# A change to a kernel

A Trainium2 kernel in Tile for eight cores. Each change is traced through the code before it is run; then its result is given, and at the end why.

## The inputs

From the reference program:

~~~python
kernel_name = 'mk_xattn_ffn_d1_seqx_r2_4e6b3f'
~~~

The reference program's inputs, by name, type and shape, before any split over the cores:

~~~text
x: bfloat16 [16, 512, 512]
ctx_1024: bfloat16 [16, 512, 512]
L0_ffn_w_gate: bfloat16 [1408, 512]
L0_ffn_w_up: bfloat16 [1408, 512]
L0_ffn_w_down: bfloat16 [512, 1408]
~~~

## The kernel

This version passes the check below. Parts that the changes do not touch are left out, as marked.

~~~python
import contextlib
import ml_dtypes
import numpy as np
import concourse.bass as bass
import concourse.tile as tile
from concourse import mybir
from concourse.kernels.custom_comms.mesh import tile_mesh_allgather_device
F32 = mybir.dt.float32
BF = mybir.dt.bfloat16
I32 = mybir.dt.int32
U16 = mybir.dt.uint16
I16 = mybir.dt.int16
ALU = mybir.AluOpType
AF = mybir.ActivationFunctionType
AX = mybir.AxisListType
GROUPS = [list(range(8))]
BIG = 1.0e30
NOGO = 1000.0
S = 32
W = 16
LG = 3
NT = 303
HR = 304
RP = W + 1
BP = 2 * W + 2
PAD = LG * (S - 1)
DROWS = PAD + HR + LG
QROWS = S * (DROWS - LG)
MPAD = LG * S
MROWS = MPAD + NT + LG
UP = NT - 256
VROWS = UP + PAD + 4
HEAD = 3 * LG
LAST_SLOTS = 28
LATE = 12
EARLY = NT - LATE * LG
KEY = 2.0 ** 22
GRIDK = 2.0 ** 22 + 1
SIXTH = float(np.float32(1 / 6.0))
TIEDOWN = 1.0 + 2.0 ** -21
ISH = 176
EDGES = [(e, LG - 1 - e) for e in range(LG)] + [(e, LG - e) for e in range(LG)]
def input_shard_spec():
    m = ("core_a", "core_b", "hbm")
    return {
        "x": (m, None, None),
        "ctx_1024": (m, None, None),
        "L0_ffn_w_gate": (m, None),
        "L0_ffn_w_up": (m, None),
        "L0_ffn_w_down": (None, m),
    }
class Tables:
    def __init__(self):
        self.parts, self.at, self.n = [], {}, 0
    def add(self, name, arr):
        a = np.zeros((128, arr.shape[1]), np.float32)
        a[: arr.shape[0]] = arr
        self.parts.append(a)
        self.at[name] = (self.n, arr.shape[1])
        self.n += arr.shape[1]
def make_tables():
# ... lines 62 to 98 left out
    return t
def keep_warm(nc, ps, ident, m, n):
    for i in range(n):
        nc.tensor.matmul(ps[:, 0:m.shape[1]], ident, m, start=True, stop=True)
class Plan:
    def __init__(self):
        self.ops = []
    def add(self, eng, dur, fn, reads=(), writes=(), late=0.0):
        self.ops.append((eng, dur, fn, tuple(reads), tuple(writes), late))
    def emit(self, crit=False):
        n = len(self.ops)
        deps = [set() for _ in range(n)]
# ... lines 111 to 144 left out
def pool_quant(nc, pool, x, nb, out, P, tag, gi):
    x3 = x.rearrange("p (n k) -> p n k", k=16)
    n = nb * 16
    am = pool.tile([P, nb], F32, name=tag + "am" + str(gi))
    for o in range(0, nb, 4):
        yield lambda o=o: nc.vector.tensor_reduce(out=am[:, o:o + 4], in_=x3[:, o:o + 4, :], axis=AX.X, op=ALU.max, apply_absolute_value=True)
    sc = pool.tile([P, nb], F32, name=tag + "sc" + str(gi))
    rs = pool.tile([P, nb], F32, name=tag + "rs" + str(gi))
    y = pool.tile([P, n], F32, name=tag + "y")
    m = pool.tile([P, n], F32, name=tag + "m")
# ... lines 155 to 165 left out
def load_weights(tc, nc, ins, wp, every, mine, wps, ident, single):
    NG, ND = 128 * 704, 88 * 1024
    gu = wp.tile([88, 4, 512], BF, name="gu")
    nc.sync.dma_start(out=gu[:, 0:2, :], in_=ins["L0_ffn_w_gate"][:, :].rearrange("(t p) d -> p t d", p=88))
    nc.sync.dma_start(out=gu[:, 2:4, :], in_=ins["L0_ffn_w_up"][:, :].rearrange("(t p) d -> p t d", p=88))
    dn = wp.tile([128, 4, ISH], BF, name="dn")
    nc.sync.dma_start(out=dn[:], in_=ins["L0_ffn_w_down"][:, :].rearrange("(t p) d -> p t d", p=128))
    guq = wp.tile([88, 4, 512], BF, name="guq")
    dnq = wp.tile([128, 4 * ISH], BF, name="dnq")
    for gi in range(2):
        yield from pool_quant(nc, wp, gu[:, 2 * gi:2 * gi + 2, :].rearrange("p a b -> p (a b)"), 64, guq[:, 2 * gi:2 * gi + 2, :].rearrange("p a b -> p (a b)"), 88, "w", gi)
    yield from pool_quant(nc, wp, dn[:].rearrange("p a b -> p (a b)"), 44, dnq[:], 128, "w", 2)
    mg = [wp.tile([128, 4, ISH], BF, name=f"mg{i}") for i in range(2)]
    md = wp.tile([88, 2, 512], BF, name="md")
    for gi in range(2):
        for t in range(2):
            ps = wps.tile([128, 4, 88], BF, name="wpsg")
            for kt in range(4):
                nc.tensor.transpose(ps[:, kt, :], guq[:, 2 * gi + t, 128 * kt:128 * kt + 128], ident[0:88, 0:88])
            nc.scalar.copy(mg[gi][:, :, 88 * t:88 * t + 88], ps[:])
    for t in range(2):
        ps = wps.tile([88, 512], BF, name="wpsg")
        for kt in range(4):
            o = kt * ISH + 88 * t
            nc.tensor.transpose(ps[:, 128 * kt:128 * kt + 128], dnq[:, o:o + 88], ident)
        nc.scalar.copy(md[:, t, :], ps[:])
    for gi in range(2):
        nc.gpsimd.dma_start(out=mine[0][0, gi * NG:(gi + 1) * NG].rearrange("(p f) -> p f", p=128), in_=mg[gi][:].rearrange("p a b -> p (a b)"))
    nc.gpsimd.dma_start(out=mine[1][0, :].rearrange("(t p d) -> p t d", p=88, t=2), in_=md[:])
    for m, e in zip(mine, every):
        if single:
            for r in range(8):
                nc.gpsimd.dma_start(out=e[r:r + 1, :], in_=m[:, :])
        else:
            tile_mesh_allgather_device(tc, e[:, :].flatten(), m[:, :].flatten(), replica_groups=GROUPS)
def fetch_weights(nc, every, WG, WU, WD):
    NG = 128 * 704
    for r in range(8):
        for gi, w in ((0, WG), (1, WU)):
            nc.sync.dma_start(out=w[:, :, ISH * r:ISH * r + ISH], in_=every[0][r, gi * NG:(gi + 1) * NG].rearrange("(p a b) -> p a b", p=128, a=4))
    nc.sync.dma_start(out=WD[:], in_=every[1][:, :].flatten().rearrange("(t p d) -> p t d", p=128, d=512))
def dtw(tc, nc, C, ident, load, xn, cn, MT, MuB, ML, cr, weights, late):
    with tc.tile_pool(name="wt", bufs=1) as wt, tc.tile_pool(name="ddram", bufs=1, space=bass.MemoryType.DRAM) as dd:
        T = wt.tile([128, NT, BP], I16, name="T")
        cell = wt.tile([128, 1], F32, name="cell")
        Md = dd.tile([1, (3 * S * (MROWS - LG) + S * MROWS) * W], BF, name="Md")
        Mv = dd.tile([1, 4 * S * (VROWS + LG) * W], BF, name="Mv")
        with tc.tile_pool(name="wave", bufs=1) as wv:
            wave1(tc, nc, wv, dd, C, ident, load, xn, cn, cr, weights, T, cell, Md, Mv)
        late()
        wave2(tc, nc, C, ident, T, cell, Md, Mv, MT, MuB, ML)
def columns(half, lane0, lane1):
    for a, b, p, d in (((0, 4, 28, 1), (4, 32, 0, 1)), ((0, 28, 27, -1), (28, 32, 31, -1)))[half]:
        p += d * (max(a, lane0) - a)
        a, b = max(a, lane0), min(b, lane1)
        if a < b:
            e = p + d * (b - a)
            yield slice(a, b), slice(p, e if e >= 0 else None, d)
def md_rows(Md, u0, n):
    d = Md[:, :]
    return bass.AP(d.tensor, d.offset + (MPAD + u0) * W, [[S * (MROWS - LG) * W, 4], [MROWS * W, S], [1, n * W]])
def mv_rows(Mv, v0, n):
    d = Mv[:, :]
    return bass.AP(d.tensor, d.offset + v0 * W, [[S * (VROWS + LG) * W, 4], [VROWS * W, S], [1, n * W]])
CHUNKS = ((0, 32), (32, 32), (64, 64), (128, 64), (192, 64), (256, 48))
def distances(tc, nc, pre, pps, dps, C, ident, load, xn, cn, U, D, Dd, early, late, blocks):
    V, A, G, P = "dve", "act", "pool", "pe"
    plan = Plan()
    def rows(r0, n):
        d = Dd[:, :]
        return bass.AP(d.tensor, d.offset + (PAD + r0) * RP, [[QROWS * RP, 4], [DROWS * RP, S], [1, n * RP]])
    xT = pre.tile([128, 4, 2, 512], BF, name="xT")
    xR = pre.tile([128, 4, 2, 512], BF, name="xR")
    cT = pre.tile([128, 4, 2, 512], BF, name="cT")
    one = pre.tile([128, 1], BF, name="one")
    ax = pre.tile([128, 8, 16], BF, name="ax")
    ac = pre.tile([128, 8, 16], BF, name="ac")
    axT = pre.tile([16, 2, 512], BF, name="axT")
    axR = pre.tile([16, 2, 512], BF, name="axR")
    acT = pre.tile([16, 2, 512], BF, name="acT")
    st = pre.tile([128, 8, 6], F32, name="st")
    mv = pre.tile([128, 8, 2], F32, name="mv")
    sq = pre.tile([128, 512], F32, name="sq")
    sm = lambda n: pre.tile([128, 8], F32, name=n)
    ve, sd, rstd, bb, sg, ssum, aa, tm, ts, tb, ta = [sm(n) for n in ("ve", "sd", "rstd", "bb", "sg", "ssum", "aa", "tm", "ts", "tb", "ta")]
    px = [pps.tile([128, 2, 512], BF, name=f"px{i}") for i in range(3)]
    mis = pps.tile([128, 64], F32, name="mis")
    SB = pre.tile([128, 16], F32, name="SB")
    rh = pre.tile([128, 2, 8, 16], F32, name="rhm")
    stgs = [pre.tile([128, 64, RP], F32, name=f"stg{i}") for i in range(2)]
    plan.add("dma", 3.4, lambda: load(0), [], ["x0", "id"])
    plan.add("dma", 1.6, lambda: load(1), [], ["c0"])
    plan.add("dma", 1.6, lambda: load(2), [], ["x1"])
# ... lines 259 to 275 left out
                def tp(p=p, src=src, b=b, k2=k2):
                    for k in range(2):
                        for jb in range(4):
                            nc.tensor.transpose(p[:, k, 128 * jb:128 * jb + 128], src[:, 4 * b + jb, 128 * (k2 + k):128 * (k2 + k) + 128], ident)
# ... lines 280 to 295 left out
            def sums(b=b, jb=jb):
                for kt in range(4):
                    nc.tensor.matmul(mis[:, 4 * b + jb:4 * b + jb + 1], cT[:, kt, b, 128 * jb:128 * jb + 128], one[:], start=kt == 0, stop=kt == 3)
# ... lines 299 to 301 left out
    small(V, lambda: nc.vector.tensor_scalar(out=ve[:], in0=mv[:, :, 1], scalar1=1e-5, scalar2=None, op0=ALU.add), mvs, ["ve"])
    small(A, lambda: nc.scalar.activation(out=sd[:], in_=ve[:], func=AF.Sqrt), ["ve"], ["sd"])
    wide = lambda v, k: v.unsqueeze(2).to_broadcast([128, 8, k])
    def part(eng, e, v, key, dst, where, tmp, dk):
        for c0, k in where:
            small(eng, lambda c0=c0, k=k: e.tensor_copy(dst[:, :, c0:c0 + k], wide(v, k)), [key], [f"{dk}{c0}"])
        if tmp is not None:
            c0 = where[0][0]
            small(eng, lambda: e.tensor_tensor(out=tmp[:], in0=v, in1=dst[:, :, c0], op=ALU.subtract), [key, f"{dk}{c0}"], [key + "'"])
# ... lines 311 to 314 left out
    small(V, lambda: nc.vector.scalar_tensor_tensor(out=bb[:], in0=mv[:, :, 1], scalar=-256.0, in1=rstd[:], op0=ALU.mult, op1=ALU.mult), ["rstd"] + mvs, ["bb"])
# ... lines 316 to 328 left out
        plan.add(V, 0.2, lambda back=back, bm=bm: nc.vector.tensor_tensor(out=rh[:, back, :, :], in0=bm.unsqueeze(1).to_broadcast([128, 8, 16]), in1=wide(rstd[:], 16), op=ALU.mult), ["rstd", "ct"], [f"rh{back}"])
        def scales(back=back):
            for b in range(2):
                o = 64 * back + 32 * b
                for jb in range(4):
                    nc.tensor.matmul(mis[o:o + 32, 16:32], C("ab" if back else "af")[:, 32 * jb:32 * jb + 32], rh[:, back, 4 * b + jb, :], start=jb == 0, stop=jb == 3)
# ... lines 335 to 337 left out
    acs = [f"ac{c}" for c in range(9)]
    def taug(p, src, rev=False):
        for g in range(8):
            b, jb = g // 4, g % 4
            nc.tensor.transpose(p[0:16, b, 128 * jb:128 * jb + 128], src[:, g, :], ident)
# ... lines 343 to 362 left out
    def skew(ch):
        r0, nr = CHUNKS[ch]
        nc.sync.dma_start(out=rows(r0, nr), in_=stgs[ch % 2][:, 0:nr, :].rearrange("p a b -> p (a b)"))
        n = nr if ch + 1 < len(CHUNKS) else NT - r0
        src = Dd[:, :]
        t0 = r0 if ch else HEAD
        n -= t0 - r0
        s_ap = bass.AP(src.tensor, src.offset + (PAD + t0) * RP, [[(DROWS - LG) * RP, 128], [1, n * RP]])
        nc.sync.dma_start(out=D[:, t0:t0 + n, :].rearrange("p a b -> p (a b)"), in_=s_ap)
    pd0 = dps.tile([128, 16, 32], F32, name="pd")
    for kts in ((0, 1), (2, 3)):
        plan.add(P, 2.1, lambda kts=kts: products(pd0, 0, 16, 0, 32, kts), [f"{m}{b}{kts[0]}" for m in ("xT", "xR", "cT") for b in range(2)], [f"pd0{kts[0]}"])
    plan.add(P, 1.2, lambda: products(pd0, 0, 16, 0, 32, [4]), ["axT", "axR", "acT", "pd00", "pd02"], ["pd0"])
    rl0 = pre.tile([128, 16, 32], F32, name="rl0")
    plan.add(V, 0.6, lambda: nc.vector.scalar_tensor_tensor(out=rl0[:], in0=pd0[:], scalar=0.0, in1=SB[:].unsqueeze(2).to_broadcast([128, 16, 32]), op0=ALU.min, op1=ALU.mult), ["pd0", "SB"], ["rl0"])
    plan.add(A, 0.6, lambda: nc.scalar.activation(out=stgs[0][:, 0:32, 1:RP].rearrange("p r c -> p c r"), in_=rl0[:], func=AF.Sqrt), ["rl0", "stg"], ["stgd"])
    with tc.manual_schedule():
        plan.emit(crit=True)
# ... lines 381 to 387 left out
        for ch in range(1, len(CHUNKS)):
# ... lines 389 to 392 left out
            for c0 in range(0, 16, wc):
                pd = dps.tile([128, wc, nr], F32, name="pd")
                products(pd, c0, wc, r0, nr, range(5))
                rl = pre.tile([128, wc, nr], F32, name="rl", bufs=2)
# ... lines 397 to 402 left out
def wave1(tc, nc, wv, dd, C, ident, load, xn, cn, cr, weights, T, cell, Md, Mv):
        sp = mybir.EngineType
        D = wv.tile([128, NT, RP], F32, name="D")
        R = wv.tile([128, NT + 1, RP], F32, name="R")
        U = wv.tile([128, NT + 2, RP], F32, name="U")
        Dd = dd.tile([1, (3 * QROWS + S * DROWS) * RP], F32, name="Dd")
        Z = wv.tile([128, (PAD + 4) * W], BF, name="Z")
        def early():
            nc.gpsimd.memset(R[:, 0, :], BIG)
            nc.gpsimd.memset(Z[:], 0.0)
            nc.gpsimd.memset(T[:, :, BP - 1:BP], 1)
            nc.gpsimd.memset(T[:, :, 0:1], 32767)
        def late():
            nc.gpsimd.memset(U[:, 0:LG, :], BIG)
            nc.gpsimd.tensor_copy(R[:, 0, 0:1], C("r0"))
        with tc.tile_pool(name="wb", bufs=1) as wb, tc.tile_pool(name="wps", bufs=1, space=bass.MemoryType.PSUM) as wps:
            def blocks():
                for b in range(2):
                    for k in range(2):
                        pf = wps.tile([128, 512], F32, name="pf")
                        nc.tensor.matmul(pf[:], ident[1], cn[:, 4 * b + k, :], start=True, stop=True)
                        nc.scalar.copy(cr[:, b, k, :], pf[:])
            with tc.tile_pool(name="pre", bufs=1) as pre, tc.tile_pool(name="pps", bufs=1, space=bass.MemoryType.PSUM) as pps, \
                    tc.tile_pool(name="dps", bufs=2, space=bass.MemoryType.PSUM) as dps:
# ... lines 427 to 434 left out
            def choices(t0, n):
                c0 = t0 // CH * CH
                if c0 not in live:
                    live[c0] = [wb.tile([128, CH, W], BF, name=x, bufs=2) for x in ("L", "V", "Ee", "Ww", "Rr")]
                L, V = live[c0][:2]
                k = t0 - c0
                yield lambda: nc.vector.tensor_tensor(out=L[:, k:k + n, ::-1], in0=R[:, t0 + 1:t0 + 1 + n, 0:W], in1=U[:, t0:t0 + n, 1:RP], op=ALU.is_lt)
                yield lambda: nc.vector.tensor_tensor(out=V[:, k:k + n, ::-1], in0=R[:, t0:t0 + n, 1:RP], in1=R[:, t0:t0 + n, 0:W], op=ALU.is_lt)
            def thresholds(c0, n):
                L, V, Ee, Ww, Rr = [x[:, 0:n, :] for x in live[c0]]
                tv = T[:, c0:c0 + n, 1:1 + 2 * W].rearrange("p t (c k) -> p t c k", k=2)
                nc.gpsimd.tensor_tensor(out=Ee, in0=V, in1=L, op=ALU.subtract)
                nc.gpsimd.tensor_tensor(out=Ww, in0=V, in1=L, op=ALU.add)
                nc.scalar.activation(out=Ee, in_=Ee, func=AF.Relu, scale=NOGO, bias=-1.0)
                nc.scalar.activation(out=tv[:, :, :, 0], in_=Ee, func=AF.Copy, bias=1.0)
                nc.scalar.activation(out=Rr, in_=Ww, func=AF.Relu, scale=-1.0, bias=1.0)
                nc.scalar.activation(out=tv[:, :, :, 1], in_=Rr, func=AF.Copy, bias=1.0)
# ... lines 452 to 481 left out
            with tc.manual_schedule(engines={sp.DVE}):
                crossing(tc, nc, wb, C, R, T, cell)
def crossing(tc, nc, pool, C, R, T, cell):
    with tc.tile_pool(name="cps", bufs=1, space=bass.MemoryType.PSUM) as cps:
        sm = lambda n, w=16, p=128: pool.tile([p, w], F32, name="x" + n)
# ... lines 487 to 490 left out
        gps = cps.tile([64, 16], F32, name="gps")
        ges = cps.tile([64, LG + 1], F32, name="ges")
        nc.tensor.matmul(gps[:], C("perm"), R[:, NT, 1:RP], start=True, stop=True)
        nc.tensor.matmul(ges[:], C("perm1"), R[:, NT:NT - LG - 1:-1, W], start=True, stop=True)
        lo = lambda v, *a: v[0:64, a[0]:a[1]] if a else v[0:64, :]
        F1, F0 = R[0:64, NT - 1, 1:RP], R[0:64, NT - 1, 0:W]
        nc.vector.tensor_tensor(out=lo(ub), in0=F1, in1=F0, op=ALU.min)
        nc.vector.tensor_tensor(out=lo(dg), in0=F0, in1=F1, op=ALU.is_le)
        nc.vector.tensor_tensor(out=lo(dg), in0=lo(dg), in1=C("kdiag")[0:64, :], op=ALU.mult)
        nc.vector.tensor_tensor(out=lo(Wt, 0, 16), in0=lo(ub), in1=gps[:, ::-1], op=ALU.add)
        for k in range(2):
# ... lines 502 to 504 left out
        def lane_min(src, dst):
            nc.vector.tensor_reduce(out=gx[0:64, 0:1], in_=src, axis=AX.X, op=ALU.min)
            nc.vector.transpose(gy[0:64, :], gx[0:64, :])
            nc.vector.tensor_reduce(out=gx[0:64, 1:2], in_=gy[0:64, :], axis=AX.X, op=ALU.min)
            nc.vector.stream_shuffle(dst, gx[0:64, 1:2], [0] * 32)
        lane_min(lo(Wt), gm[0:64, :])
        nc.vector.scalar_tensor_tensor(out=lo(nv), in0=lo(Wt), scalar=gm[0:64, :], in1=lo(vj), op0=ALU.is_gt, op1=ALU.add)
        lane_min(lo(nv), val[0:64, :])
        nc.vector.tensor_scalar(out=lo(tail), in0=lo(val), scalar1=KEY / 2048, scalar2=2.0 ** 23, op0=ALU.mult, op1=ALU.add)
        nc.vector.tensor_scalar(out=lo(gm), in0=lo(tail), scalar1=2.0 ** 23, scalar2=-2048.0, op0=ALU.subtract, op1=ALU.mult)
        nc.vector.tensor_scalar(out=lo(tail), in0=lo(tail), scalar1=-1.0, scalar2=2.0 ** 23 + 635, op0=ALU.mult, op1=ALU.add)
        nc.vector.scalar_tensor_tensor(out=lo(cell), in0=lo(val), scalar=KEY, in1=lo(gm), op0=ALU.mult, op1=ALU.add)
        nc.vector.stream_shuffle(cell[64:128, :], tail[0:64, :], [0] * 32)
        nc.vector.memset(T[0:64, NT - 1, :], 32767)
        for p0, t in ((0, NT - 2), (64, NT - 1)):
            nc.vector.tensor_scalar(out=T[p0:p0 + 64, t:t - LG:-1, 0], in0=C("halo")[p0:p0 + 64, :], scalar1=cell[p0:p0 + 64, :], scalar2=32767.0, op0=ALU.is_lt, op1=ALU.mult)
def wave2(tc, nc, C, ident, T, cell, Md, Mv, MT, MuB, ML):
        sp = mybir.EngineType
        with tc.tile_pool(name="wave2", bufs=1) as w2:
            B = w2.tile([128, NT + 1, BP], U16, name="B")
            Mu = w2.tile([128, 2, 128, W], BF, name="Mu")
            Mu2 = w2.tile([128, 128, W], BF, name="Mu2")
            nc.scalar.activation(out=Mu[0:1, 1, 0, 0:1], in_=C("r0")[0:1, :], func=AF.Silu)
            nc.gpsimd.memset(B[:, 0, :], 0)
            nc.gpsimd.tensor_copy(B[:, 0, BP - 1:BP], C("e0"))
            nc.gpsimd.memset(Mu[:, 0, :, :], 0.0)
            nc.gpsimd.memset(Mu2[:], 0.0)
            bv = B[:, 0, 1:1 + 2 * W].rearrange("p (c k) -> p c k", k=2)
            nc.vector.tensor_scalar(out=bv[:, :, 0], in0=C("cells"), scalar1=cell[:], scalar2=None, op0=ALU.is_gt)
            left = [(s + 1) % 32 for s in range(32)]
            Tu = T[:].bitcast(U16)
# ... lines 536 to 542 left out
            def extract(u0, n, fast):
                ht = w2.tile([128, UP, W], BF, name="ht", bufs=2)
                mt = ML if fast else w2.tile([128, UP, W], BF, name="mt", bufs=2)
                zv = B[:, u0 + 1:u0 + 1 + n, 0:2 * W].rearrange("p t (c k) -> p t c k", k=2)[:, :, :, 0]
                hv = B[:, u0:u0 + n, 1:1 + 2 * W].rearrange("p t (c k) -> p t c k", k=2)[:, :, :, 0]
                m, h = mt[:, 0:n, :], ht[:, 0:n, :]
                if fast:
                    nc.vector.tensor_scalar(out=h, in0=hv, scalar1=1.0, scalar2=0.0, op0=ALU.min, op1=ALU.max)
                    nc.vector.scalar_tensor_tensor(out=m, in0=zv, scalar=1.0, in1=h, op0=ALU.min, op1=ALU.subtract)
                else:
                    zt = w2.tile([128, UP, W], BF, name="zt", bufs=2)
                    nc.scalar.activation(out=h, in_=hv, func=AF.Relu, scale=-1.0, bias=1.0)
                    nc.scalar.activation(out=zt[:, 0:n, :], in_=zv, func=AF.Relu, scale=-1.0, bias=1.0)
                    nc.gpsimd.tensor_tensor(out=m, in0=h, in1=zt[:, 0:n, :], op=ALU.subtract)
                if u0 == 0:
                    nc.gpsimd.memset(mt[0:64, 0, :], 0.0)
                nc.sync.dma_start(out=md_rows(Md, u0, n), in_=m.rearrange("p a b -> p (a b)"))
                return m
            def unskew(blk, dst, lane0, lanes, p0, pstep):
                src = Md[:, :]
                for qq in range(4):
                    o = (MPAD + NT - 128 * blk - 128 + (qq * S + lane0) * (MROWS - LG)) * W
                    s_ap = bass.AP(src.tensor, src.offset + o, [[(MROWS - LG) * W, lanes], [1, 128 * W]])
                    p = p0 + pstep * qq
                    (nc.scalar if qq % 2 and lanes > LATE else nc.sync).dma_start(out=dst[p:p + lanes, :, :].rearrange("p a b -> p (a b)"), in_=s_ap)
            with tc.tile_pool(name="mps", bufs=2, space=bass.MemoryType.PSUM) as mps:
                m = extract(0, UP, False)
                mr = w2.tile([128, UP, W], BF, name="mr")
                nc.gpsimd.tensor_copy(mr[:, ::-1, :], m)
                nc.sync.dma_start(out=mv_rows(Mv, 0, UP), in_=mr[:].rearrange("p a b -> p (a b)"))
                src = Mv[:, :]
                nc.sync.dma_start(out=Mu2[:, 0:UP + 1, :].rearrange("p a b -> p (a b)"), in_=bass.AP(src.tensor, src.offset, [[(VROWS + LG) * W, 128], [1, (UP + 1) * W]]))
                u0 = UP
                for u1 in (79, 111, 143, 175):
                    extract(u0, u1 - u0, False)
                    u0 = u1
                o = (MPAD + NT - 256) * W
                src = Md[:, :]
                nc.sync.dma_start(out=Mu[:, 1, :, :].rearrange("p a b -> p (a b)"), in_=bass.AP(src.tensor, src.offset + o, [[(MROWS - LG) * W, 128], [1, 128 * W]]))
                for k4 in range(4):
                    pm = mps.tile([128, 4, 128], F32, name="pm4")
                    for k in range(4):
                        nc.tensor.matmul(pm[:, k, :], Mu[:, 1, :, 4 * k4 + k], ident[0], start=True, stop=False)
                        nc.tensor.matmul(pm[:, k, :], Mu2[:, :, 15 - 4 * k4 - k], ident[2], start=False, stop=True)
                    v = pm[:].rearrange("p c (q s) -> p q c s", q=4)
                    c0 = 4 * k4
                    o, ob = [m[:, 1, :, :].rearrange("p q (s c) -> p q c s", c=W) for m in MT]
                    for ls, ps in columns(0, 0, S):
                        nc.scalar.copy(o[:, :, 15 - c0:11 - c0 if c0 < 12 else None:-1, ps], v[:, 0:2, :, ls])
                    for ls, ps in columns(1, 0, S):
                        nc.scalar.copy(ob[:, :, c0:c0 + 4, ps], v[:, 2:4, :, ls])
                for u1 in (207, 235, 251, 261, EARLY):
                    m = extract(u0, u1 - u0, False)
                    u0 = u1
                with tc.manual_schedule():
                    unskew(0, Mu[:, 0, :, :], LATE, S - LATE, LATE, 32)
                    warm = mps.tile([128, 512], F32, name="warm")
                    keep_warm(nc, warm, ident[0], m.rearrange("p a b -> p (a b)"), 1)
                    keep_warm(nc, warm, ident[0], MT[0][:, 1, 0, :], 13)
                    extract(EARLY, NT - LAST_SLOTS - EARLY, False)
                    o, ob = [m[:, 0, :, :].rearrange("p q (s c) -> p q c s", c=W) for m in MT]
                    rest = []
                    for h in range(2):
                        pm = mps.tile([128, 8, 128], BF, name="pm")
                        for k in range(8):
                            nc.tensor.transpose(pm[:, k, :], Mu[:, 0, :, 8 * h + k], ident[0])
                        v = pm[:].rearrange("p c (q s) -> p q c s", q=4)
                        for ls, ps in columns(0, LATE, S):
                            nc.scalar.copy(o[:, :, 15 - 8 * h:7 - 8 * h if h == 0 else None:-1, ps], v[:, 0:2, :, ls])
                        for i, (ls, ps) in enumerate(columns(1, LATE, S)):
                            if i == 0:
                                nc.scalar.copy(ob[:, :, 8 * h:8 * h + 8, ps], v[:, 2:4, :, ls])
                            else:
                                rest.append((ob[:, :, 8 * h:8 * h + 8, ps], v[:, 2:4, :, ls]))
                    for d, v in rest:
                        nc.scalar.copy(d, v)
                    extract(NT - LAST_SLOTS, LAST_SLOTS, True)
                    unskew(0, MuB, 0, LATE, 0, LATE)
                    keep_warm(nc, warm, ident[0], MT[0][:, 1, 0, :], 5)
def first_strips(nc, plan, buf, ident, MuB, MT):
    pt = buf("pt", 0)
    pv = pt[:].rearrange("p a b -> p (a b)")[:, 0:4 * LATE * W].rearrange("p (c l) -> p c l", c=W)
    def tb():
        for k in range(W):
            nc.tensor.transpose(pv[:, k, :], MuB[:, :, k], ident[0:4 * LATE, 0:4 * LATE])
    plan.add("dma", 9.5, lambda: None, [], ["MuB"])
    plan.add("pe", 0.9, tb, ["MuB"], ["pt"])
    for qq in range(4):
        o = MT[qq // 2][:, 0, qq % 2, :].rearrange("p (s c) -> p c s", c=W)
        for i, (ls, ps) in enumerate(columns(qq // 2, 0, LATE)):
            v = pv[:, :, LATE * qq + ls.start:LATE * qq + ls.stop]
            plan.add("act", 0.3, lambda o=o[:, ::-1, ps] if qq < 2 else o[:, :, ps], v=v: nc.scalar.copy(o, v), ["pt"], [f"MTB{qq}{i}"])
PIECES = ((0, 6), (6, 11))
LAST = ((0, 6), (6, 9), (9, 11))
SLOTS = dict.fromkeys(("mv", "st", "ve", "rstd", "nb"), 8)
SLOTS["x2"] = 8
SLOTS.update(dict.fromkeys(("xl", "xy", "xka", "xq"), 2))
SLOTS.update(dict.fromkeys(("xam", "xsc", "xrs", "ham", "hsc", "hrs"), 4))
SLOTS.update(dict.fromkeys(("xqT", "hh", "hy", "hka", "hq", "hT"), 3))
SLOTS["hq"] = 2
def ffn_tile(nc, plan, buf, C, ident, W3, MT, cr, cn, xn, om, g, pos, send, last):
    WG, WU, WD = W3
    b, jb = g // 4, g % 4
    key = lambda n, *a: (n, pos % SLOTS[n]) + a
    sb = lambda n: buf(n, pos % SLOTS[n])
    V, A, G, P = "dve", "act", "pool", "pe"
    pe = buf("pe", 0)
    js = slice(128 * jb, 128 * jb + 128)
    x2, mv, st, ve, rstd, nb = [sb(n) for n in ("x2", "mv", "st", "ve", "rstd", "nb")]
    def expand():
        for blk in (1, 0):
            nc.tensor.matmul(pe[:], MT[0][:, blk, b, js], cr[:, b, blk, :], start=blk == 1, stop=False)
            nc.tensor.matmul(pe[:], MT[1][:, blk, b, js], cn[:, 4 * b + 3 - blk, :], start=False, stop=False)
        nc.tensor.matmul(pe[:], ident, xn[:, g, :], start=False, stop=True)
    plan.add(P, 1.35, expand, [[f"MTB{b}1"], [], [f"MTB{2 + b}0"], [f"MTB{b}0", f"MTB{2 + b}0"]][jb], [("pe", 0)])
    if pos == 1:
        plan.add(P, 1.1, lambda: keep_warm(nc, buf("po", 0), ident, xn[:, g, :], 4), [("pe", 0)], ["warm"])
    xl = sb("xl")
    xparts = ((0, 16), (16, 32)) if pos == 0 else ((0, 32),)
    if pos == 0:
        plan.add(V, 0.7, lambda: nc.vector.bn_stats(st[:], pe[:]), [("pe", 0)], [key("st")])
        plan.add(P, 0.8, lambda: keep_warm(nc, buf("po", 0), ident, xn[:, g, :], 3), [key("st")], ["warm"])
        plan.add(V, 0.1, lambda: nc.vector.bn_aggr(mv[:], st[:]), [key("st")], [key("mv")])
        plan.add(A, 0.55, lambda: nc.scalar.copy(x2[:], pe[:]), [("pe", 0)], [key("x2")])
    else:
        plan.add(A, 0.55, lambda: nc.scalar.activation(out=x2[:], in_=pe[:], func=AF.Identity, accum_out=st[:, 0:1]), [("pe", 0)], [key("x2"), key("st")])
        plan.add(G, 0.15, lambda: nc.gpsimd.tensor_scalar(out=mv[:, 0:1], in0=st[:, 0:1], scalar1=-1.0 / 512, scalar2=1.0, op0=ALU.mult, op1=ALU.mult), [key("st")], [key("mv")])
        plan.add(A, 0.75, lambda: nc.scalar.activation(out=xl[:], in_=x2[:], func=AF.Square, bias=mv[:, 0:1], accum_out=st[:, 1:2]), [key("x2"), key("mv")], [key("xl", 0), key("st", 1)])
    if pos == 0:
        plan.add(V, 0.07, lambda: nc.vector.tensor_scalar(out=ve[:], in0=mv[:, 1:2], scalar1=1e-5, scalar2=None, op0=ALU.add), [key("mv")], [key("ve")])
    else:
        plan.add(G, 0.15, lambda: nc.gpsimd.tensor_scalar(out=ve[:], in0=st[:, 1:2], scalar1=1.0 / 512, scalar2=1e-5, op0=ALU.mult, op1=ALU.add), [key("st", 1)], [key("ve")])
    plan.add(G, 0.5, lambda: nc.gpsimd.tensor_tensor(out=rstd[:], in0=ve[:], in1=C("mhalf"), op=ALU.pow), [key("ve")], [key("rstd")])
    if pos == 0:
        plan.add(V, 0.07, lambda: nc.vector.scalar_tensor_tensor(out=nb[:], in0=mv[:, 0:1], scalar=-1.0, in1=rstd[:], op0=ALU.mult, op1=ALU.mult), [key("mv"), key("rstd")], [key("nb")])
    else:
        plan.add(G, 0.15, lambda: nc.gpsimd.tensor_tensor(out=nb[:], in0=mv[:, 0:1], in1=rstd[:], op=ALU.mult), [key("mv"), key("rstd")], [key("nb")])
    for pi, (n0, n1) in enumerate(xparts):
        sl = slice(16 * n0, 16 * n1)
        if pos == 0:
            plan.add(V, 0.25, lambda sl=sl: nc.vector.tensor_scalar(out=xl[:, sl], in0=x2[:, sl], scalar1=rstd[:], scalar2=nb[:], op0=ALU.mult, op1=ALU.add), [key("x2"), key("rstd"), key("nb")], [key("xl", pi)])
            continue
        plan.add(A, 0.2 + (n1 - n0) * 0.0156, lambda sl=sl: nc.scalar.activation(out=xl[:, sl], in_=x2[:, sl], func=AF.Identity, scale=rstd[:], bias=nb[:]), [key("x2"), key("rstd"), key("nb")], [key("xl", pi)])
    def quant(tag, x, out, src, dst, piece, n0, n1, fast=False):
        nblk = n1 - n0
        n = nblk * 16
        bufs = [sb(tag + t) for t in ("am", "sc", "rs", "y", "ka")]
        am, sc, rs = [t[:, n0:n1] for t in bufs[:3]]
        y, ka, x, out = [t[:, 16 * n0:16 * n1] for t in bufs[3:] + [x, out]]
        k = lambda t: key(tag + t, piece)
        blocks = lambda v: v.rearrange("p (n k) -> p n k", k=16)
        wide = lambda v: v.unsqueeze(2).to_broadcast([128, nblk, 16])
        plan.add(V, 0.07 + n / 960, lambda: nc.vector.tensor_reduce(out=am, in_=blocks(x), axis=AX.X, op=ALU.max, apply_absolute_value=True), [src], [k("am")])
        plan.add(V, 0.1, lambda: nc.vector.tensor_scalar(out=sc, in0=am, scalar1=SIXTH * TIEDOWN, scalar2=1e-12 * TIEDOWN, op0=ALU.mult, op1=ALU.max), [k("am")], [k("sc")])
        plan.add(V, 0.05 + nblk * 0.0066, lambda: nc.vector.reciprocal(rs, sc), [k("sc")], [k("rs")])
        ge, gn, gd = (V, nc.vector, 0.07 + n / 960) if fast else (G, nc.gpsimd, 0.1 + n * 0.00172)
        plan.add(ge, gd, lambda: gn.tensor_tensor(out=blocks(y), in0=blocks(x), in1=wide(rs), op=ALU.mult), [src, k("rs")], [k("y")])
        plan.add(A, 0.2 + n * 0.00076, lambda: nc.scalar.activation(out=ka, in_=y, func=AF.Abs, scale=GRIDK), [k("y")], [k("ka")])
        for _ in range(2):
            plan.add(V, 0.07 + n / 960, lambda: nc.vector.scalar_tensor_tensor(out=y, in0=ka, scalar=GRIDK, in1=y, op0=ALU.max, op1=ALU.subtract), [k("ka"), k("y")], [k("y")])
        plan.add(ge, gd, lambda: gn.tensor_tensor(out=blocks(out), in0=blocks(y), in1=wide(sc), op=ALU.mult), [k("y"), k("sc")], [dst])
    xq = sb("xq")
    for pi, (n0, n1) in enumerate(xparts):
        quant("x", xl, xq, key("xl", pi), key("xq", pi), pi, n0, n1, pos == 0)
    if pos == 0:
        plan.add(P, 1.3, lambda: keep_warm(nc, buf("po", 0), ident, xn[:, g, :], 5), [key("xka", 1)], ["warm"])
    px = buf("px", 0)
    xqT = sb("xqT")
    def tx(n0, n1):
        for kt in range(n0 // 8, n1 // 8):
            nc.tensor.transpose(px[:, kt, :], xq[:, 128 * kt:128 * kt + 128], ident)
    for pi, (n0, n1) in enumerate(xparts):
        plan.add(P, 0.01 * (n1 - n0), lambda n0=n0, n1=n1: tx(n0, n1), [key("xq", pi)], ["px"] if pi == 0 else [("px", pi)])
    plan.add(A, 0.5, lambda: nc.scalar.copy(xqT[:], px[:]), ["px"] + [("px", pi) for pi in range(1, len(xparts))], [key("xqT")])
    hh, hq, hT = sb("hh"), sb("hq"), sb("hT")
    pt, po = buf("pt", 0), buf("po", 0)
    for pi, (k0, k1) in enumerate(LAST if last else PIECES):
        n = 64 * (k1 - k0)
        hk = key("hh", pi)
        for ci in range(2):
            i = plan.turn = getattr(plan, "turn", 0) ^ 1
            pg, pu = buf("pg", i), buf("pu", i)
            cs = slice(128 * k0 + ci * n, 128 * k0 + ci * n + n)
            def up(w, p, n=n, cs=cs):
                for kt in range(4):
                    nc.tensor.matmul(p[:, 0:n], xqT[:, kt, :], w[:, kt, cs], start=kt == 0, stop=kt == 3)
# ... lines 729 to 731 left out
            plan.add(V, 0.07 + n / 960, lambda pu=pu, n=n, cs=cs: nc.vector.tensor_tensor(out=hh[:, cs], in0=hh[:, cs], in1=pu[:, 0:n], op=ALU.mult), [hk + (ci,), ("pu", i)], [hk])
# ... lines 733 to 735 left out
        def th(k0=k0, k1=k1):
            for k in range(k0, k1):
                nc.tensor.transpose(pt[:, k - k0, :], hq[:, 128 * k:128 * k + 128], ident)
        def down(k0=k0, k1=k1):
            for k in range(k0, k1 if last else 0):
                for t, hs in ((po, slice(0, 256)), (pe, slice(256, 512))):
                    nc.tensor.matmul(t[:, hs], hT[:, k, :], WD[:, k, hs], start=k == 0, stop=False)
            for k in range(k0, 0 if last else k1):
                nc.tensor.matmul(po[:], hT[:, k, :], WD[:, k, :], start=k == 0, stop=k == 10)
# ... lines 745 to 752 left out
            def dhalf(hs=hs, pd=pd):
                for k in range(LAST[2][0], 11):
                    nc.tensor.matmul(pd[:, hs], hT[:, k, :], WD[:, k, hs], start=False, stop=k == 10)
            plan.add(P, 0.3, dhalf, [key("hT", pi) for pi in range(3)], [("po", 0) if half == 0 else ("pe", 0)])
            plan.add(V, 0.35, lambda hs=hs, pd=pd: nc.vector.tensor_tensor(out=om[:, pos % 4, hs], in0=x2[:, hs], in1=pd[:, hs], op=ALU.add), [key("x2"), ("po", 0) if half == 0 else ("pe", 0)], [("om", g, half)])
            plan.add(G, 0.2, lambda hs=hs, half=half: send(g, hs, half), [("om", g, half)], [], late=0.2)
        return
    plan.add(V, 0.62, lambda: nc.vector.tensor_tensor(out=om[:, pos % 4, :], in0=x2[:], in1=po[:], op=ALU.add), [key("x2"), ("po", 0)], [("om", g)])
    plan.add(G, 0.2, lambda: send(g, slice(0, 512), 0), [("om", g)], [], late=1.5)
def body(tc, ins, out, single=False):
    nc = tc.nc
    tb = make_tables()
    tb.add("mhalf", np.full((128, 1), -0.5))
    table = nc.inline_tensor(np.concatenate(tb.parts, 1).astype(np.float32))
    with contextlib.ExitStack() as es, tc.tile_pool(name="keep", bufs=1) as keep:
        ct = keep.tile([128, tb.n], F32, name="ct")
        xn = keep.tile([128, 8, 512], BF, name="xn")
        cn = keep.tile([128, 8, 512], BF, name="cn")
        ib = keep.tile([128, 128], BF, name="ib")
        fb = keep.tile([128, 256], BF, name="fb")
# ... lines 773 to 777 left out
        C = lambda n: ct[:, tb.at[n][0]:tb.at[n][0] + tb.at[n][1]]
        def load(i):
            b = i // 2
            if i == 0:
                nc.scalar.dma_start(out=ib[:], in_=idt[:, 0:128])
            if i < 4:
                nc.sync.dma_start(out=(cn if i % 2 else xn)[:, 4 * b:4 * b + 4, :], in_=ins["ctx_1024" if i % 2 else "x"][b, :, :].rearrange("(j p) d -> p j d", p=128))
            elif i == 5:
                x = ins["x"]
                for b in range(2):
                    nc.sync.dma_start(out=xn[:, 4 * b:4 * b + 3, :], in_=x[b, 64:448, :].rearrange("(j p) d -> p j d", p=128))
                    nc.sync.dma_start(out=xn[0:64, 4 * b + 3, :], in_=x[b, 448:512, :])
                    nc.sync.dma_start(out=xn[64:128, 4 * b + 3, :], in_=x[b, 0:64, :])
            else:
                nc.sync.dma_start(out=ct[:], in_=table[:, :])
                nc.sync.dma_start(out=fb[:], in_=idt[:, 128:384])
        MT = [keep.tile([128, 2, 2, 512], BF, name=f"MT{i}") for i in range(2)]
        ML = keep.tile([128, LAST_SLOTS, W], BF, name="ML")
        MuB = keep.tile([4 * LATE, 128, W], BF, name="MuB")
        cr = keep.tile([128, 2, 2, 512], BF, name="cr")
        wd = es.enter_context(tc.tile_pool(name="wdram", bufs=1, space=bass.MemoryType.DRAM))
        sizes = (2 * 128 * 704, 176 * 512)
        mine = [wd.tile([1, n], BF, name=f"wmine{i}") for i, n in enumerate(sizes)]
        every_w = [wd.tile([8, n], BF, name=f"wevery{i}") for i, n in enumerate(sizes)]
        W3 = []
        def late():
            lp = es.enter_context(tc.tile_pool(name="late", bufs=1, side="right"))
            W3.extend([lp.tile([128, 4, 1408], BF, name="WG"), lp.tile([128, 4, 1408], BF, name="WU"), lp.tile([128, 11, 512], BF, name="WD")])
            fetch_weights(nc, every_w, *W3)
        dtw(tc, nc, C, (ib[:], fb[:, 0:128], fb[:, 128:256]), load, xn, cn, MT, MuB, ML, cr, lambda wp, wps: load_weights(tc, nc, ins, wp, every_w, mine, wps, ib[:], single), late)
        with tc.tile_pool(name="ffn", bufs=1) as fp, tc.tile_pool(name="fps", bufs=1, space=bass.MemoryType.PSUM) as ps, \
                tc.tile_pool(name="odram", bufs=1, space=bass.MemoryType.DRAM) as od:
            shapes = {"pe": ([128, 512], F32, 1), "po": ([128, 512], F32, 1), "pg": ([128, 512], F32, 2), "pu": ([128, 512], F32, 2), "pt": ([128, 8, 128], BF, 1), "px": ([128, 4, 128], BF, 1),
                      "x2": ([128, 512], F32), "mv": ([128, 2], F32), "st": ([128, 6], F32), "ve": ([128, 1], F32), "rstd": ([128, 1], F32), "nb": ([128, 1], F32),
                      "xl": ([128, 512], F32), "xq": ([128, 512], BF), "xqT": ([128, 4, 128], BF), "hh": ([128, 1408], F32), "hq": ([128, 1408], BF), "hT": ([128, 11, 128], BF)}
            for t, n in (("x", 32), ("h", 88)):
                for m in ("am", "sc", "rs"):
                    shapes[t + m] = ([128, n], F32)
                for m in ("y", "ka"):
                    shapes[t + m] = ([128, 16 * n], F32)
            made = {}
            def buf(n, i):
                if (n, i) not in made:
                    sh = shapes[n]
                    made[n, i] = (ps if len(sh) == 3 else fp).tile(sh[0], sh[1], name=f"{n}_{i}")
                return made[n, i]
            om = fp.tile([128, 4, 512], BF, name="om")
            def rows(g, cols):
                b, j = g // 4, g % 4
                o = out[:, :, cols].rearrange("(r b) j d -> j r b d", b=2)[:, :, b, :]
                if j < 3:
                    return [(slice(0, 128), o[64 + 128 * j:192 + 128 * j, :, :])]
                return [(slice(0, 64), o[448:512, :, :]), (slice(64, 128), o[0:64, :, :])]
            order = (1, 5, 0, 4, 3, 7, 2, 6)
            every = [od.tile([8, 128 * 512], BF, name=f"every{g}") for g in order[:4]] + [fp.tile([128, 8, 512], BF, name=f"every{g}") for g in order[4:7]] + [fp.tile([128, 8, 256], BF, name=f"everyl{h}") for h in range(2)]
            whole = lambda e: e[:] if len(e.shape) == 3 else e[:, :]
            def run(cc):
                def send(g, cols, half):
                    if cc is None:
                        for p, o in rows(g, cols):
                            nc.sync.dma_start(out=o[:, 0, :], in_=om[p, order.index(g) % 4, cols])
                        return
                    i = order.index(g) + half
                    ev = every[i][:, :].rearrange("r (p f) -> p r f", p=128) if i < 4 else every[i][:]
                    inc = cc.remote_dma_broadcast_einops(ev, om[:, order.index(g) % 4, cols], remote_sem=cc.sems[i], repeat="R p f -> S p R f")
                    cc.wait_inc(cc.sems[i], inc, acquire=[whole(every[i])])
                    for p, o in rows(g, cols):
                        nc.sync.dma_start(out=o, in_=ev[p, :, :])
                plan = Plan()
                first_strips(nc, plan, buf, ib[:], MuB, MT)
                for pos, g in enumerate(order):
                    ffn_tile(nc, plan, buf, C, ib[:], W3, MT, cr, cn, xn, om, g, pos, send, pos == 7)
                with tc.manual_schedule():
                    plan.emit()
            if single:
                run(None)
            else:
                with tc.collective(replica_groups=GROUPS, shared_outs=[whole(e) for e in every], sems=9) as cc:
                    run(cc)
def kernel(tc, ins, outs):
    body(tc, ins, outs[0])
~~~

## The check

Each version is built for the chip and then run in the instruction-level simulator with its race detector on. The run must end, and the outputs must be finite and agree with the reference within bounds. A version can fail by a data race, a semaphore race, a deadlock, NaN or inf, wrong values, a read of memory that it has not written, or a refusal by the build. The simulator fills memory that was never written with NaN and refuses most reads of bytes that still belong to an earlier tile. Tile gives a tile its slot at its first write; tiles of one tag take their slots in the order in which the code first writes them, while other ready work may be reordered; a deadlock over slots is found when the kernel is built. The race detector takes semaphore waits and drains, with what follows from them, as order. Queue order serves between TensorE's matmuls and transposes, except in the row-tile case below; on another engine it does not order a compute instruction's write after an earlier compute instruction's read, whatever the distance. It also counts as data races, when nothing orders them, two engines on one PSUM bank and 32-partition quadrant, reads included; two matmuls from different row tiles of one tiling mode into one bank and quadrant; and two Pool instructions in which different Q7 cores both read or both write the same 16 partitions, the cores being counted from each operand's start partition. A wait on an engine's compute instruction covers its earlier compute instructions. Most reads of SBUF or PSUM bytes last written under another tensor's name are refused, padding included.

## Change 1, to the kernel above

~~~diff
--- before.py
+++ after.py
@@ -31,7 +31,7 @@
 UP = NT - 256
 VROWS = UP + PAD + 4
 HEAD = 3 * LG
-LAST_SLOTS = 28
+LAST_SLOTS = 14
 LATE = 12
 EARLY = NT - LATE * LG
 KEY = 2.0 ** 22
@@ -204,7 +204,7 @@
         for gi, w in ((0, WG), (1, WU)):
             nc.sync.dma_start(out=w[:, :, ISH * r:ISH * r + ISH], in_=every[0][r, gi * NG:(gi + 1) * NG].rearrange("(p a b) -> p a b", p=128, a=4))
     nc.sync.dma_start(out=WD[:], in_=every[1][:, :].flatten().rearrange("(t p d) -> p t d", p=128, d=512))
-def dtw(tc, nc, C, ident, load, xn, cn, MT, MuB, ML, cr, weights, late):
+def dtw(tc, nc, C, ident, load, xn, cn, MT, MuB, ML, cr, weights, late, first):
     with tc.tile_pool(name="wt", bufs=1) as wt, tc.tile_pool(name="ddram", bufs=1, space=bass.MemoryType.DRAM) as dd:
         T = wt.tile([128, NT, BP], I16, name="T")
         cell = wt.tile([128, 1], F32, name="cell")
@@ -213,7 +213,7 @@
         with tc.tile_pool(name="wave", bufs=1) as wv:
             wave1(tc, nc, wv, dd, C, ident, load, xn, cn, cr, weights, T, cell, Md, Mv)
         late()
-        wave2(tc, nc, C, ident, T, cell, Md, Mv, MT, MuB, ML)
+        wave2(tc, nc, C, ident, T, cell, Md, Mv, MT, MuB, ML, first)
 def columns(half, lane0, lane1):
     for a, b, p, d in (((0, 4, 28, 1), (4, 32, 0, 1)), ((0, 28, 27, -1), (28, 32, 31, -1)))[half]:
         p += d * (max(a, lane0) - a)
@@ -518,7 +518,7 @@
         nc.vector.memset(T[0:64, NT - 1, :], 32767)
         for p0, t in ((0, NT - 2), (64, NT - 1)):
             nc.vector.tensor_scalar(out=T[p0:p0 + 64, t:t - LG:-1, 0], in0=C("halo")[p0:p0 + 64, :], scalar1=cell[p0:p0 + 64, :], scalar2=32767.0, op0=ALU.is_lt, op1=ALU.mult)
-def wave2(tc, nc, C, ident, T, cell, Md, Mv, MT, MuB, ML):
+def wave2(tc, nc, C, ident, T, cell, Md, Mv, MT, MuB, ML, first):
         sp = mybir.EngineType
         with tc.tile_pool(name="wave2", bufs=1) as w2:
             B = w2.tile([128, NT + 1, BP], U16, name="B")
@@ -598,7 +598,8 @@
                     unskew(0, Mu[:, 0, :, :], LATE, S - LATE, LATE, 32)
                     warm = mps.tile([128, 512], F32, name="warm")
                     keep_warm(nc, warm, ident[0], m.rearrange("p a b -> p (a b)"), 1)
-                    keep_warm(nc, warm, ident[0], MT[0][:, 1, 0, :], 13)
+                    first()
+                    keep_warm(nc, warm, ident[0], MT[0][:, 1, 0, :], 12)
                     extract(EARLY, NT - LAST_SLOTS - EARLY, False)
                     o, ob = [m[:, 0, :, :].rearrange("p q (s c) -> p q c s", c=W) for m in MT]
                     rest = []
@@ -640,6 +641,11 @@
 SLOTS.update(dict.fromkeys(("xam", "xsc", "xrs", "ham", "hsc", "hrs"), 4))
 SLOTS.update(dict.fromkeys(("xqT", "hh", "hy", "hka", "hq", "hT"), 3))
 SLOTS["hq"] = 2
+def expand_block1(nc, pe, ident, MT, cr, cn, xn, g):
+    b, js = g // 4, slice(128 * (g % 4), 128 * (g % 4) + 128)
+    nc.tensor.matmul(pe[:], ident, xn[:, g, :], start=True, stop=False)
+    nc.tensor.matmul(pe[:], MT[0][:, 1, b, js], cr[:, b, 1, :], start=False, stop=False)
+    nc.tensor.matmul(pe[:], MT[1][:, 1, b, js], cn[:, 4 * b + 2, :], start=False, stop=False)
 def ffn_tile(nc, plan, buf, C, ident, W3, MT, cr, cn, xn, om, g, pos, send, last):
     WG, WU, WD = W3
     b, jb = g // 4, g % 4
@@ -650,10 +656,10 @@
     js = slice(128 * jb, 128 * jb + 128)
     x2, mv, st, ve, rstd, nb = [sb(n) for n in ("x2", "mv", "st", "ve", "rstd", "nb")]
     def expand():
-        for blk in (1, 0):
-            nc.tensor.matmul(pe[:], MT[0][:, blk, b, js], cr[:, b, blk, :], start=blk == 1, stop=False)
-            nc.tensor.matmul(pe[:], MT[1][:, blk, b, js], cn[:, 4 * b + 3 - blk, :], start=False, stop=False)
-        nc.tensor.matmul(pe[:], ident, xn[:, g, :], start=False, stop=True)
+        if pos > 0:
+            expand_block1(nc, pe, ident, MT, cr, cn, xn, g)
+        for h, c in enumerate((cr[:, b, 0, :], cn[:, 4 * b + 3, :])):
+            nc.tensor.matmul(pe[:], MT[h][:, 0, b, js], c, start=False, stop=h == 1)
     plan.add(P, 1.35, expand, [[f"MTB{b}1"], [], [f"MTB{2 + b}0"], [f"MTB{b}0", f"MTB{2 + b}0"]][jb], [("pe", 0)])
     if pos == 1:
         plan.add(P, 1.1, lambda: keep_warm(nc, buf("po", 0), ident, xn[:, g, :], 4), [("pe", 0)], ["warm"])
@@ -663,24 +669,22 @@
         plan.add(V, 0.7, lambda: nc.vector.bn_stats(st[:], pe[:]), [("pe", 0)], [key("st")])
         plan.add(P, 0.8, lambda: keep_warm(nc, buf("po", 0), ident, xn[:, g, :], 3), [key("st")], ["warm"])
         plan.add(V, 0.1, lambda: nc.vector.bn_aggr(mv[:], st[:]), [key("st")], [key("mv")])
-        plan.add(A, 0.55, lambda: nc.scalar.copy(x2[:], pe[:]), [("pe", 0)], [key("x2")])
     else:
         plan.add(A, 0.55, lambda: nc.scalar.activation(out=x2[:], in_=pe[:], func=AF.Identity, accum_out=st[:, 0:1]), [("pe", 0)], [key("x2"), key("st")])
         plan.add(G, 0.15, lambda: nc.gpsimd.tensor_scalar(out=mv[:, 0:1], in0=st[:, 0:1], scalar1=-1.0 / 512, scalar2=1.0, op0=ALU.mult, op1=ALU.mult), [key("st")], [key("mv")])
         plan.add(A, 0.75, lambda: nc.scalar.activation(out=xl[:], in_=x2[:], func=AF.Square, bias=mv[:, 0:1], accum_out=st[:, 1:2]), [key("x2"), key("mv")], [key("xl", 0), key("st", 1)])
     if pos == 0:
-        plan.add(V, 0.07, lambda: nc.vector.tensor_scalar(out=ve[:], in0=mv[:, 1:2], scalar1=1e-5, scalar2=None, op0=ALU.add), [key("mv")], [key("ve")])
+        plan.add(G, 0.55, lambda: nc.gpsimd.tensor_scalar(out=rstd[:], in0=mv[:, 1:2], scalar1=1e-5, scalar2=-0.5, op0=ALU.add, op1=ALU.pow), [key("mv")], [key("rstd")])
     else:
         plan.add(G, 0.15, lambda: nc.gpsimd.tensor_scalar(out=ve[:], in0=st[:, 1:2], scalar1=1.0 / 512, scalar2=1e-5, op0=ALU.mult, op1=ALU.add), [key("st", 1)], [key("ve")])
-    plan.add(G, 0.5, lambda: nc.gpsimd.tensor_tensor(out=rstd[:], in0=ve[:], in1=C("mhalf"), op=ALU.pow), [key("ve")], [key("rstd")])
-    if pos == 0:
-        plan.add(V, 0.07, lambda: nc.vector.scalar_tensor_tensor(out=nb[:], in0=mv[:, 0:1], scalar=-1.0, in1=rstd[:], op0=ALU.mult, op1=ALU.mult), [key("mv"), key("rstd")], [key("nb")])
-    else:
+        plan.add(G, 0.5, lambda: nc.gpsimd.tensor_tensor(out=rstd[:], in0=ve[:], in1=C("mhalf"), op=ALU.pow), [key("ve")], [key("rstd")])
         plan.add(G, 0.15, lambda: nc.gpsimd.tensor_tensor(out=nb[:], in0=mv[:, 0:1], in1=rstd[:], op=ALU.mult), [key("mv"), key("rstd")], [key("nb")])
     for pi, (n0, n1) in enumerate(xparts):
         sl = slice(16 * n0, 16 * n1)
         if pos == 0:
-            plan.add(V, 0.25, lambda sl=sl: nc.vector.tensor_scalar(out=xl[:, sl], in0=x2[:, sl], scalar1=rstd[:], scalar2=nb[:], op0=ALU.mult, op1=ALU.add), [key("x2"), key("rstd"), key("nb")], [key("xl", pi)])
+            plan.add(V, 0.25, lambda sl=sl: nc.vector.tensor_scalar(out=xl[:, sl], in0=pe[:, sl], scalar1=mv[:, 0:1], scalar2=rstd[:], op0=ALU.subtract, op1=ALU.mult), [("pe", 0), key("mv"), key("rstd")], [key("xl", pi)])
+            if pi == 1:
+                plan.add(A, 0.55, lambda: nc.scalar.copy(x2[:], pe[:]), [("pe", 0), key("xl", 0), key("xl", 1)], [key("x2")])
             continue
         plan.add(A, 0.2 + (n1 - n0) * 0.0156, lambda sl=sl: nc.scalar.activation(out=xl[:, sl], in_=x2[:, sl], func=AF.Identity, scale=rstd[:], bias=nb[:]), [key("x2"), key("rstd"), key("nb")], [key("xl", pi)])
     def quant(tag, x, out, src, dst, piece, n0, n1, fast=False):
@@ -800,14 +804,18 @@
         mine = [wd.tile([1, n], BF, name=f"wmine{i}") for i, n in enumerate(sizes)]
         every_w = [wd.tile([8, n], BF, name=f"wevery{i}") for i, n in enumerate(sizes)]
         W3 = []
+        made = {}
+        order = (1, 5, 0, 4, 3, 7, 2, 6)
         def late():
             lp = es.enter_context(tc.tile_pool(name="late", bufs=1, side="right"))
             W3.extend([lp.tile([128, 4, 1408], BF, name="WG"), lp.tile([128, 4, 1408], BF, name="WU"), lp.tile([128, 11, 512], BF, name="WD")])
             fetch_weights(nc, every_w, *W3)
-        dtw(tc, nc, C, (ib[:], fb[:, 0:128], fb[:, 128:256]), load, xn, cn, MT, MuB, ML, cr, lambda wp, wps: load_weights(tc, nc, ins, wp, every_w, mine, wps, ib[:], single), late)
+            ep = es.enter_context(tc.tile_pool(name="eps", bufs=1, space=bass.MemoryType.PSUM, side="right"))
+            made["pe", 0] = ep.tile([128, 512], F32, name="pe")
+        dtw(tc, nc, C, (ib[:], fb[:, 0:128], fb[:, 128:256]), load, xn, cn, MT, MuB, ML, cr, lambda wp, wps: load_weights(tc, nc, ins, wp, every_w, mine, wps, ib[:], single), late, lambda: expand_block1(nc, made["pe", 0], ib[:], MT, cr, cn, xn, order[0]))
         with tc.tile_pool(name="ffn", bufs=1) as fp, tc.tile_pool(name="fps", bufs=1, space=bass.MemoryType.PSUM) as ps, \
                 tc.tile_pool(name="odram", bufs=1, space=bass.MemoryType.DRAM) as od:
-            shapes = {"pe": ([128, 512], F32, 1), "po": ([128, 512], F32, 1), "pg": ([128, 512], F32, 2), "pu": ([128, 512], F32, 2), "pt": ([128, 8, 128], BF, 1), "px": ([128, 4, 128], BF, 1),
+            shapes = {"po": ([128, 512], F32, 1), "pg": ([128, 512], F32, 2), "pu": ([128, 512], F32, 2), "pt": ([128, 8, 128], BF, 1), "px": ([128, 4, 128], BF, 1),
                       "x2": ([128, 512], F32), "mv": ([128, 2], F32), "st": ([128, 6], F32), "ve": ([128, 1], F32), "rstd": ([128, 1], F32), "nb": ([128, 1], F32),
                       "xl": ([128, 512], F32), "xq": ([128, 512], BF), "xqT": ([128, 4, 128], BF), "hh": ([128, 1408], F32), "hq": ([128, 1408], BF), "hT": ([128, 11, 128], BF)}
             for t, n in (("x", 32), ("h", 88)):
@@ -815,7 +823,6 @@
                     shapes[t + m] = ([128, n], F32)
                 for m in ("y", "ka"):
                     shapes[t + m] = ([128, 16 * n], F32)
-            made = {}
             def buf(n, i):
                 if (n, i) not in made:
                     sh = shapes[n]
@@ -828,7 +835,6 @@
                 if j < 3:
                     return [(slice(0, 128), o[64 + 128 * j:192 + 128 * j, :, :])]
                 return [(slice(0, 64), o[448:512, :, :]), (slice(64, 128), o[0:64, :, :])]
-            order = (1, 5, 0, 4, 3, 7, 2, 6)
             every = [od.tile([8, 128 * 512], BF, name=f"every{g}") for g in order[:4]] + [fp.tile([128, 8, 512], BF, name=f"every{g}") for g in order[4:7]] + [fp.tile([128, 8, 256], BF, name=f"everyl{h}") for h in range(2)]
             whole = lambda e: e[:] if len(e.shape) == 3 else e[:, :]
             def run(cc):
~~~

### Trace

**Step 1. Hunks in order.**
- `LAST_SLOTS` goes from 28 to 14. It sizes `ML` and sets the split of the last two `extract` calls.
- `dtw` and `wave2` take and pass a callable `first`.
- In `wave2`, `first()` stands between two `keep_warm` calls, and the second count drops from 13 to 12.
- New `expand_block1` issues three matmuls into `pe`.
- `expand` calls it only for `pos > 0`, then adds two block-0 matmuls.
- At `pos == 0` the early `x2` copy goes; `rstd` comes from one Pool `tensor_scalar`; `ve` and `nb` are no longer written; `xl` reads `pe`; the `x2` copy follows `xl`.
- `made` and `order` move up. PSUM pool `eps` (side right) opens in `late()` and holds `pe`. `pe` leaves `shapes`.

**Step 2. Does the new split still write every Md row before it is read?**
`EARLY` = 303 - 36 = 267. The non-fast call is `extract(267, 303-14-267 = 22, False)`, covering rows 267 to 288. The fast call is `extract(289, 14, True)`, covering 289 to 302. The rows join without a gap, 22 is within `UP` = 47, and `ML[:, 0:14, :]` fills its 14 slots.

In `unskew(0, …)` lane s starts at row 303-128-3s and ends before 303-3s. The first call starts at lane 12, which ends at 267, exactly what earlier extracts wrote. The second takes lanes 0 to 11 after the fast extract; lane 0 ends at 303. Any use of `LAST_SLOTS` in the omitted part of `wave2` cannot be checked here.

**Step 3. Are the operands of `first()` written by then?**
`order[0]` = 1, so b = 0 and `js` = 128:256. `expand_block1` reads `ident` (`ib`), `xn[:, 1, :]`, `MT[0][:, 1, 0, js]`, `cr[:, 0, 1, :]`, `MT[1][:, 1, 0, js]` and `cn[:, 2, :]`.

`MT[...][:, 1, ...]` is written by `nc.scalar.copy(o[...])` and `nc.scalar.copy(ob[...])` in the `k4` loop, ahead of the manual block. `columns(0, 0, 32)` covers positions 28..31 and 0..27; `columns(1, 0, 32)` covers 27..0 and 31..28. With `k4` from 0 to 3 all 16 values of c are covered.

`cr` is written in `blocks()`, handed to `distances` inside `wave1`. `load` goes only to `wave1`, so the reordering `load(5)` of `xn` cannot come after `wave2` in program order. The semaphores follow from recorded accesses, so the matmuls wait for these writers.

**Step 4. Does the accumulation in `pe` survive until `pos` 0 finishes it?**
First matmul: `start=True` on `ident`/`xn`, all 128 partitions and 512 fp32 columns, one whole bank. This clears the bits, overwrites, and sets them. The next two use `start=False` and add. Later, `expand` at `pos` 0 adds `MT[0]` with `cr[:, 0, 0, :]` and `MT[1]` with `cn[:, 3, :]`, the last with `stop=True`.

Between them PE writes `warm`, `pm` and `po`. The Trainium skill's PSUM page states that `first_mm` clears only the bank holding its output, so another tile's start leaves `pe`'s bits set provided `pe` owns its bank; step 5 checks that. For `pos` 1 to 7, `expand_block1` starts the group afresh. The index `4*b+2` equals the old `4*b+3-1`, and `4*b+3` is the old block-0 index. The five terms are the same in another order, so only fp32 rounding can move.

**Step 5. PSUM room and lifetime.**
In `wave2`, `mps` has bufs=2 and three names: `pm4` (4·128·4 = 2048 bytes), `warm` (2048) and `pm` (8·128·2 = 2048). That is 6 banks; with `pe`, 7 of 8. In the last phase `po` 1, `pg` 2, `pu` 2, `pt` 1, `px` 1 make 7; with `pe`, exactly 8.

`late()` runs after the `wave` block has closed, so `wps`, `pps`, `dps` and `cps` are gone. `pe` takes its slot at the first matmul, after those releases, and is held to the end with no other tile of its tag. `fps` closes before the ExitStack closes `eps`. No slot is waited for in a circle.

**Step 6. Can `pos` 0 read MT block 0 too soon?**
With jb = 1 the plan's read list is `[]`. `js` covers s positions 8 to 15. Lanes below 12 land, in half 0, on 28..31 and 0..7, and in half 1 on 27..16. Neither meets 8..15, so these columns come from the lanes 12 and up copied in `wave2`. The list is right.

**Step 7. The new `pos` 0 normalisation.**
`bn_stats` and `bn_aggr` fill `mv`. Pool computes `(mv[:,1]+1e-5)^-0.5` into `rstd`, SBUF to SBUF. `pow` already runs on Pool in the `mhalf` form; here its exponent is an immediate. VectorE computes `(pe - mean) * rstd`, equal to the old `x2*rstd + nb`. It has one PSUM tensor input and two fp32 [128,1] scalars, as the Trainium skill's VectorE page requires.

Do any reads of `nb` or `ve` remain at `pos` 0? The Activation form of `xl` lies after `continue`, and the `ve` and `nb` operations are in the else branches. `ve_0` and `nb_0` are tiles that nobody accesses, hence never read unwritten. With 8 slots they are not reused by another position.

**Step 8. The moved `x2` copy and bank sharing.**
The copy is added when `pi == 1`, with reads `("pe", 0)`, `("xl", 0, 0)` and `("xl", 0, 1)`, so ScalarE follows both `xl` reads of the bank by VectorE. The recorded accesses also serialise two engines on one bank. `x2` is next read in the final add into `om`, which lists `key("x2")`.

The next write of `pe` is `expand` at `pos` 1, declaring `("pe", 0)` as written, while all new readers declare it as read. The body of `emit` is partly omitted; the declarations are complete, and the copy is last among the readers.

**Step 9. Names.**
`made` and `order` are defined before `late` and the lambda use them. `made["pe", 0]` is set in `late()`, before `wave2` calls `first`. `buf("pe", 0)` finds it, so the missing `shapes` entry is never looked up. SBUF shrinks through `ML`.

**Step 10. Forecast.**
No fault was followed to a failure. The riskiest new access is the group in `pe` left open from `wave2` into the next phase; the private bank in `eps` and the single `start=True` in `expand_block1` close it. Residual doubt lies in the right-side PSUM pool and the Pool `pow` immediate. The version is expected to pass.

Verdict before the run: it passes the check (chance of passing: 83 in 100).

### Result

The version was refused by the build.

~~~text
AssertionError: tensor_scalar on nc.gpsimd: op0=add and op1=pow must each be one of bypass, add, subtract, mult, max, min, is_equal, is_gt, is_ge, is_le, is_lt, the Pool engine's TENSOR_SCALAR op set (neuron-cc: NCC_IXCG966 "Instruction engine check failed (Pool)"; a bit-vector op pair is a Vector-engine-only form there, NCC_IBIR766). not_equal and the bit-vector ops run on nc.vector.tensor_scalar; divide, pow, mod and abs_max on neither engine's tensor_scalar
~~~

## Trying a fix

The message refuses a `tensor_scalar` on `nc.gpsimd` with op0=add and op1=pow: `pow` is outside the Pool engine's op set for that instruction, and the message says that VectorE's `tensor_scalar` has none either. The only such call printed is the line that change 1 added at `pos == 0`, which folds the 1e-5 and the power -0.5 into one `rstd` write. The other printed Pool `tensor_scalar` calls use mult with mult or mult with add. The accepted baseline took its power with `tensor_tensor` against `C("mhalf")`, a different instruction. A repair can supply variance plus 1e-5 first, then that `tensor_tensor` power. VectorE forms `ve` right after its own `bn_aggr`, in a form the baseline built. The `nb` write and early `x2` copy stay removed.

~~~diff
--- before.py
+++ after.py
@@ -675,5 +675,6 @@
         plan.add(A, 0.75, lambda: nc.scalar.activation(out=xl[:], in_=x2[:], func=AF.Square, bias=mv[:, 0:1], accum_out=st[:, 1:2]), [key("x2"), key("mv")], [key("xl", 0), key("st", 1)])
     if pos == 0:
-        plan.add(G, 0.55, lambda: nc.gpsimd.tensor_scalar(out=rstd[:], in0=mv[:, 1:2], scalar1=1e-5, scalar2=-0.5, op0=ALU.add, op1=ALU.pow), [key("mv")], [key("rstd")])
+        plan.add(V, 0.07, lambda: nc.vector.tensor_scalar(out=ve[:], in0=mv[:, 1:2], scalar1=1e-5, scalar2=None, op0=ALU.add), [key("mv")], [key("ve")])
+        plan.add(G, 0.5, lambda: nc.gpsimd.tensor_tensor(out=rstd[:], in0=ve[:], in1=C("mhalf"), op=ALU.pow), [key("ve")], [key("rstd")])
     else:
         plan.add(G, 0.15, lambda: nc.gpsimd.tensor_scalar(out=ve[:], in0=st[:, 1:2], scalar1=1.0 / 512, scalar2=1e-5, op0=ALU.mult, op1=ALU.add), [key("st", 1)], [key("ve")])
~~~

Both instructions are the baseline's own forms, so the build should accept them, and `mv`, `ve` and `rstd` are declared in a chain. `ve_0` exists in `shapes`, so no space is added. The refusal came during construction and may have hidden a later fault: the right-side PSUM pool `eps`, the exact total of 8 banks, or the group left open in `pe`. By the trace these hold, so a pass is likely. Chance of passing: 84 in 100.

The patched version passed the check.

The run confirms that the refused call was the build's only objection, and that `eps`, the 8 banks and the group left open in `pe` pass together, none of them proven alone; the patched version was not run on a chip. The patch cures the fault for the check. It gives up only the fused add and power: `ve` is written again. The add could also stand on Pool, as `ve` does for later positions.

## Why change 1 failed

The rule that decides the case is the builder's op set for one instruction, as its message gives it: what Pool accepts in `tensor_tensor` need not be accepted in `tensor_scalar`. Before the change these lines were protected by keeping the two apart: the `ve` add on VectorE carried no second op, and the power was always a `tensor_tensor` with a table column as its exponent.

On a chip. The build refuses this version, so no program exists and nothing reaches a chip.

The trace in hindsight. Step 7 met the faulty line and closed it wrongly: "`pow` already runs on Pool in the `mhalf` form; here its exponent is an immediate." It carried the legality of `pow` over from one instruction to another. The step checked VectorE's operands with care but not the Pool op. The printed code gave a warning: the first kernel spends a table column, `tb.add("mhalf", np.full((128, 1), -0.5))`, and at `pos` 0 a separate add, although a single `tensor_scalar` would be shorter. This is a hint; only the builder's rule is proof. Step 10 named "the Pool `pow` immediate" as residual doubt, yet the verdict gave 83 for a pass.

The split at 267 and 289, the six banks in `mps` and the eight in the last phase hold on a recount, and the patched version passes with the early `pe` group in place. Step 4 has a harmless slip: it lists `po` among the writes between the two halves of the group. The plan puts the first `keep_warm` on `po` behind `st`, which `bn_stats` takes from the finished group, and `po` has a bank of its own in any case. Step 7 has another: the limit of one PSUM tensor input stands on the Trainium skill's PSUM page, not on its VectorE page; the new `xl` operation keeps to it.

To carry over. When a change puts an op into a `tensor_scalar`, fused or alone, check it against that instruction's own op set on that engine; an op legal in Pool `tensor_tensor`, such as `pow`, may be refused there. By the message, `pow` is refused in VectorE's `tensor_scalar` too.
